# A change to a kernel

A Trainium2 kernel in raw Bass. Each change is traced through the code before it is run; then its result is given, and at the end why.

## The inputs

From the reference program:

~~~python
kernel_name = 'mk_pixart_resid_d2_seqx_r4_76b3ec'
~~~

The reference program's inputs, by name, type and shape:

~~~text
x: float32 [1, 2048, 256]
ctx_1024: float32 [1, 1601, 256]
condB_tau: float32 [1]
fside_BxS2_0: float32 [1, 1601]
condB_pt: float32 [1]
_lenS2: int32 [1]
L0_xcond_Wq: float32 [256, 256]
L0_xcond_bq: float32 [256]
L0_xcond_Wk: float32 [256, 256]
L0_xcond_bk: float32 [256]
L0_xcond_Wv: float32 [256, 256]
L0_xcond_bv: float32 [256]
L0_xcond_Wo: float32 [256, 256]
L0_xcond_bo: float32 [256]
L0_ffn_router_w: float32 [8, 256]
L0_ffn_router_b: float32 [8]
L0_ffn_expert_w: float32 [8, 256, 256]
L0_ffn_expert_b: float32 [8, 256]
L1_xcond_W_a: float32 [256, 256]
L1_xcond_W_c: float32 [256, 512]
L1_ffn_slot_init: float32 [64, 256]
L1_ffn_w1: float32 [512, 128]
L1_ffn_b1: float32 [128]
L1_ffn_w2: float32 [128, 64]
L1_ffn_b2: float32 [64]
L1_ffn_tau: float32 [1]
L1_ffn_Wih: float32 [768, 256]
L1_ffn_Whh: float32 [768, 256]
L1_ffn_bih: float32 [768]
L1_ffn_bhh: float32 [768]
L1_ffn_wq: float32 [256, 64]
L1_ffn_bq: float32 [64]
L1_ffn_wk: float32 [256, 64]
L1_ffn_bk: float32 [64]
L1_ffn_wv: float32 [256, 256]
L1_ffn_bv: float32 [256]
L1_ffn_ln_g: float32 [256]
L1_ffn_ln_b: float32 [256]
L1_ffn_wvp: float32 [256, 256]
L1_ffn_bvp: float32 [256]
L1_ffn_wo: float32 [256, 256]
L1_ffn_bo: float32 [256]
~~~

## The kernel

This version passes the check below. Parts that the changes do not touch are left out, as marked.

~~~python
from contextlib import ExitStack
import concourse.bass as bass
from concourse import mybir
F32 = mybir.dt.float32
BF16 = mybir.dt.bfloat16
I32 = mybir.dt.int32
ALU = mybir.AluOpType
ACT = mybir.ActivationFunctionType
AX = mybir.AxisListType
P = 128
T, D = 2048, 256
S = 1601
H, E = 16, 16
KT = D // P
CT = 512
NC = T // CT
TT = CT // P
HG = 4
NG = H // HG
ST = (S + P - 1) // P
LAST = S - (ST - 1) * P
NX = 8
NE = 2 * TT * NX // 4
W = 256
NS, TOPK = 64, 8
# ... lines 26 to 28 left out
QUARTER_START = [min(q * SPLIT, S - SPLIT) for q in range(QUARTERS)]
UNITS = TT * HG * QUARTERS
SLOTS = NG * ST
# ... lines 32 to 42 stand in the diff
JOB = {name: i for i, name in enumerate(JOBS)}
USES = len(JOBS) // 2
assert len(JOBS) % 2 == 0
def need(eng, sem, value):
    if not (isinstance(value, int) and value <= 0):
        eng.wait_ge(sem, value)
# ... lines 49 to 53 left out
def rows_of(st):
    return LAST if st == ST - 1 else P
def build(nc, io):
    with ExitStack() as ctx:
# ... lines 58 to 61 left out
        def sem(name):
            return ctx.enter_context(nc.semaphore(name))
        q_parts = nc.dram_tensor("q_parts", (3, D, T + CT), BF16, kind="Internal").ap()
        k_parts = nc.dram_tensor("k_parts", (3, D, S), BF16, kind="Internal").ap()
        x3_dram = nc.dram_tensor("x3", (T, D), F32, kind="Internal").ap().rearrange("(a p) d -> p a d", p=P)
        x_dram = io["x"].rearrange("(a p) d -> p a d", p=P)
        xres = sb("xres", [P, TT, D])
        kst_raw = sb("k_stack", [P, H * S // 2 + 8])
        kst = kst_raw[:, 0:H * S // 2].bitcast(BF16).rearrange("p (h s) -> p h s", h=H)
        qst = sb("q_stack", [P, NG, HG, CT], BF16)
        v_sb = sb("v_heads", [P, ST, H, 32])
        probs_raw = sb("probs", [P, 2 * HG * CT])
        probs = probs_raw[:].rearrange("p (b h t) -> p b h t", b=2, h=HG)
        ctxT = probs_raw[:, 0:KT * S].rearrange("p (k s) -> p k s", k=KT)
        expert_w = sb("expert_w", [P, KT, NX * D])
        wqkv = expert_w[:].rearrange("p k n -> p (k n)")[:, 0:3 * KT * D]\
            .rearrange("p (w k n) -> p w k n", w=3, k=KT)
        attc = sb("attn_chunk", [P, NG, CT])
        o_raw = sb("o_unnormed", [P, CT])
        z_sb = sb("z_sb", [P, CT])
# ... lines 82 to 90 stand in the diff
        work = sb("work", [P, TT, W])
        work2 = sb("work2", [P, TT, W])
        hT = sb("hT", [P, CT])
        q32 = work[:].rearrange("p t w -> p (t w)").rearrange("p (m n) -> p m n", m=2)
        rest = work2[:].rearrange("p t w -> p (t w)").rearrange("p (m n) -> p m n", m=2)
        ident = sb("ident", [P, P])
        z_pick = sb("z_pick", [P, HG])
        z_inv = sb("z_inv", [P, TT * HG])
        one = sb("one", [P, 1])
        iota_w = z_sb[:, W:2 * W]
        keep = sb("keep", [P, W])
        gauss = sb("gauss", [P, W])
        neg_mask = sb("neg_mask", [P, W])
        win_f = sb("win_f", [P, 8])
        win_i = sb("win_i", [P, 2], I32)
# ... lines 106 to 112 stand in the diff
        rw = sb("router_w", [P, KT, NX])
        rb = sb("router_b", [P, NX])
        rank = sb("rank", [P, NX])
        eb = sb("expert_b_tiles", [TT * NX, TT, D])
        bo0 = sb("bo0", [P, D])
        bv0 = z_sb[:, 0:D]
        b2 = sb("b2", [P, NS])
        b1 = sb("b1", [P, 1])
        hbias = sb("hbias", [P, 1])
        slotT = sb("slotT", [P, KT, NS])
        slot_mean = sb("slot_mean", [P, KT])
        qk_bias = sb("qk_bias", [P, 2, KT])
        tau = sb("tau", [P, 4])
        rtau = sb("rtau", [P, 2])
        q_flat = qst[:].rearrange("p g h t -> p (g h t)")
        delta3 = q_flat[0:H, 0:3 * S].rearrange("p (a s) -> p a s", a=3)
# ... lines 129 to 135 stand in the diff
        bst = sb("bst", [P, TT, 6])
        mv = sb("mv", [P, TT, 2])
        var_e = sb("var_e", [P, TT])
        rstd = sb("rstd", [P, TT])
        neg_half = sb("neg_half", [P, TT])
        eps = sb("eps", [P, TT])
# ... lines 142 to 152 left out
        slot_acc = sb("slot_acc", [NS, D + 1])
# ... lines 154 to 177 left out
        small = late(NS, 16)
        x_end = probs_raw[:].rearrange("p (a d) -> p a d", d=D)
        ps_e = [ps(f"ps_e{i}", [P, CT]) for i in range(2)]
# ... lines 181 to 189 stand in the diff
            max_ready max_taken mx_ready mT_ready mrow_ready
            qk_ready exp_done pv_done o_taken z_cols z_inverted z_repeated z_ready att_ready
            xres_ready lg8_ready ex8_ready gate_ready negmax_ready rowsum_ready a_ready x3_ready
            lg_ready elg_ready alpha_ready
            p_si p_siT_ps p_siT p_gi p_rz p_sig p_npre p_n p_snew p_snT_ps p_snT p_qkv p_qkT p_lg
# ... lines 195 to 200 stand in the diff
        bank_filled = [sem(f"bank_filled{b}") for b in range(2)]
        bank_taken = [sem(f"bank_taken{b}") for b in range(2)]
        def bank(job):
# ... lines 204 to 208 left out
        def wait_filled(eng, job, c):
            eng.wait_ge(bank_filled[JOB[job] % 2], USES * c + JOB[job] // 2 + 1)
        def taken(ins, job):
            ins.then_inc(bank_taken[JOB[job] % 2], 1)
        def wait_taken(eng, job, c):
# ... lines 214 to 220 stand in the diff
            (w2[:], io["w2"]),
# ... lines 222 to 230 stand in the diff
        eb_loads = [(eb[NX * t:NX * t + NX, t, :], io["expert_b"]) for t in range(TT)]
        slot_loads = [
            (wihT, io["WihT"].rearrange("(k p) n -> p k n", p=P)), (whhT, io["WhhT"].rearrange("(k p) n -> p k n", p=P)),
# ... lines 234 to 238 left out
            (ln_b, io["ln_b"].partition_broadcast(NS)), (b_vp, io["bvp"].partition_broadcast(NS)),
            (slot0, io["slot_init"]), (svo[NS:NS + 1, :], io["L1_bo"].unsqueeze(0)), (b_qk[:, 0:1], io["bq"].rearrange("(p a) -> p a", a=1)),
            (b_qk[:, 1:2], io["bk"].rearrange("(p a) -> p a", a=1)),
# ... lines 242 to 299 stand in the diff
            def load_m(g):
                for a in range(2):
                    sp.dma_start(qst[MAX_ROW + a:MAX_ROW + a + 1, g, :, :], mrow[:, a, :]).then_inc(m_loaded[g], 16)
            def store_x3(c):
                sp.wait_ge(s["x3_ready"], c + 1)
                sp.dma_start(x3_dram[:, bass.ds(c * TT, TT), :], xres[:]).then_inc(s["x3_stored"], 16)
            def chunk_loads(c, behind):
                for g in range(NG):
                    sp.wait_ge(s["mrow_ready"], NG * c + g + 2)
                    load_m((g + 1) % NG)
                    load_q(sp, (g + 3) % NG, c if g == 0 else c + 1)
                    if g == NG - 1:
# ... lines 312 to 314 left out
                        sp.dma_start(xres[:], x_dram[:, bass.ds(c * TT, TT), :]).then_inc(s["x_loaded"], 16)
# ... lines 316 to 320 left out
            for dst, src in slot_loads:
                sp.dma_start(dst, src).then_inc(s["ld_slot"], 16)
# ... lines 323 to 328 left out
            for g in range(NG):
                sp.wait_ge(q_loaded[g], 96 * (NC + (g < 3)))
            sp.wait_ge(m_loaded[0], 32 * (NC + 1))
            sp.wait_ge(s["out_stored"], 16 * NC)
# ... lines 333 to 369 stand in the diff
                z_wide = z_inv[:].unsqueeze(2).broadcast_to((P, TT * HG, 32))
                pool.tensor_tensor(z_sb[:].rearrange("p (a e) -> p a e", e=32), z_wide,
                                   one[:].unsqueeze(2).broadcast_to((P, TT * HG, 32)), ALU.mult)\
# ... lines 373 to 380 left out
            def chunk(c, first):
                for k in range(SLOTS):
                    g, st = k // ST, k % ST
# ... lines 384 to 394 left out
            pool.tensor_scalar(small[:, 9:10], small[:, 8:9], 1e-5, None, ALU.add)
            pool.drain()
# ... lines 397 to 433 stand in the diff
                for h in range(HG):
                    act.wait_ge(s["qk_ready"], SLOTS * HG * c + HG * k + h + 1)
                    act.activation(probs[0:n, k % 2, h, :], ps_e[h % 2][0:n, :], ACT.Exp).then_inc(s["exp_done"], 1)
            def take_o(c, g):
                act.wait_ge(s["pv_done"], SLOTS * c + ST * (g + 1))
                need(act, s["att_ready"], NG * c + g)
                act.copy(o_raw[:], ps_o[:]).then_inc(s["o_taken"], 1)
# ... lines 441 to 444 left out
            def behind(c, k):
                if k == 9:
                    take_xnT(("t1a", "t1b"), c)
                if k == 11:
                    act.wait_ge(s["lg8_ready"], c + 1)
                    act.activation(ex8[:], lg8[:], ACT.Exp).then_inc(s["ex8_ready"], 1)
# ... lines 451 to 455 left out
                if k == 32:
                    act.wait_ge(s["negmax_ready"], c + 1)
                    act.activation(tail[:], st4[:, 0, :], ACT.Exp, bias=neg_big[:, 0:1])
                    for t in range(TT):
                        last = act.activation(work2[:, t, :], work[:, t, :], ACT.Exp, bias=st4[:, 0, t:t + 1],
# ... lines 461 to 476 left out
                if k == 42:
                    act.wait_ge(s["lg_ready"], c + 1)
                    for t in range(TT):
                        last = act.activation(elg[:, t, :], lg[:, t, :], ACT.Exp, bias=st4[:, 1, t:t + 1])
                    last.then_inc(s["elg_ready"], 1)
# ... lines 482 to 484 left out
            def chunk(c, first):
                for k in range(SLOTS):
                    g, st = k // ST, k % ST
# ... lines 488 to 502 left out
            act.wait_ge(s["p_nmax"], 1)
            act.activation(att_s, ps_x[0:NS, 0:NS], ACT.Exp, bias=small[:, 2:3], scale=DQ ** -0.5,
# ... lines 505 to 563 stand in the diff
                if u == 0:
                    pe.wait_ge(q_loaded[j % NG], 96 * (c + j // NG + 1))
# ... lines 566 to 568 left out
                          start=True, stop=True).then_inc(s["max_ready"], 1)
            def max_rows(n1):
# ... lines 571 to 577 stand in the diff
            pe.wait_ge(s["ld_fill"], N_FILL)
            pe.wait_ge(s["ld_expert"], 32)
            def pv(c, k, half):
                cols = slice(CT // 2 * half, CT // 2 * (half + 1))
                g, st = k // ST % NG, k % ST
                n = rows_of(st)
                if half == 0:
                    if st == 0:
                        need(pe, s["o_taken"], NG * c + g)
                    pe.wait_ge(s["exp_done"], HG * (SLOTS * c + k + 1))
# ... lines 588 to 593 left out
            def z_columns(c, g):
                pe.wait_ge(s["o_taken"], NG * c + g + 1)
                pe.wait_ge(s["mrow_ready"], NG * c + g + 2)
# ... lines 597 to 718 left out
            def chunk(c, first):
                for k in range(SLOTS):
                    g, st = k // ST, k % ST
# ... lines 722 to 777 left out
            product(ps_m[0:NS, 3, 0:D], sT, wvs).then_inc(s["p_qkv"], 1)
            pe.wait_ge(s["p_qkT"], 1)
            pe.matmul(ps_x[0:NS, 0:NS], qkT[:, 0, :], qkT[:, 1, :], start=True, stop=True).then_inc(s["p_lg"], 1)
            pe.wait_ge(s["p_attn"], 1)
            pe.transpose(ps_x[0:NS, P:P + NS], att_s, ident[0:NS, 0:NS]).then_inc(s["p_attT_ps"], 1)
            pe.wait_ge(s["p_attT"], 1)
            pe.matmul(ps_m[0:NS, 0, 0:D], att_sT, comm, start=True, stop=True).then_inc(s["p_comm"], 1)
            transpose_slots(y_ln, "p_y", "p_yT_ps")
            pe.wait_ge(s["p_yT"], 1)
            product(ps_m[0:NS, 1, 0:D], sT, wvps).then_inc(s["p_sv"], 1)
            transpose_slots(vec, "p_svb", "p_svT_ps")
            pe.wait_ge(s["p_svT"], 1)
            product(ps_m[0:NS, 2, 0:D], sT, wos).then_inc(s["p_svo"], 1)
            pe.wait_ge(s["p_svo_sb"], 1)
            for c in range(NC):
                if c >= 2:
                    pe.wait_ge(s["out_ready"], c - 1)
                for t in range(TT):
                    mm = pe.matmul(ps_m[:, 2 * (c % 2) + t // 2, D * (t % 2):D * (t % 2) + D],
                                   alphaT[:, CT * c + P * t:CT * c + P * t + P], svo, start=True, stop=True)
                mm.then_inc(s["out_psum"], 1)
# ... lines 799 to 805 stand in the diff
            dve.tensor_copy(win_f[:, 4:5], win_i[:, 0:1])
            dve.tensor_scalar(rtau[:, 1:2], rtau[:, 0:1], -1.0, None, ALU.mult)
# ... lines 808 to 814 left out
            dve.tensor_copy(win_i[:, 1:2], win_f[:, 3:4]).then_inc(s["masks_ready"], 1)
            dve.tensor_scalar(rtau[:, 0:1], rtau[:, 0:1], 0.1, None, ALU.add)
            dve.drain()
# ... lines 818 to 883 stand in the diff
                col = TT * h + t
                dve.tensor_reduce(mx[:, q, col:col + 1], ps_m[:, u % 2, 0:SPLIT], AX.X, ALU.max)\
                   .then_inc(s["max_taken"], 1)
            def max_columns():
                dve.drain()
                dve.tensor_reduce(mxc[:], mx[:].rearrange("p q c -> p c q"), AX.X, ALU.max).then_inc(s["mx_ready"], 1)
                dve.drain()
            def max_out(n1):
# ... lines 892 to 894 left out
                dve.scalar_tensor_tensor(out=mrow[:, 1, :], in0=ps_x[0:HG * TT, 0:P], scalar=-1.0, in1=mrow[:, 0, :],
                                         op0=ALU.mult, op1=ALU.subtract).then_inc(s["mrow_ready"], 1)
# ... lines 897 to 901 left out
            def invert_z(c, g):
                dve.wait_ge(s["z_cols"], NG * c + g + 1)
                dve.reciprocal(z_inv[:], ps_x[:, 0:TT * HG]).then_inc(s["z_inverted"], 1)
# ... lines 905 to 924 stand in the diff
                    dve.drain()
                    if e % 2 == 0:
                        wait_filled(dve, f"e{i}", c)
                    last = dve.scalar_tensor_tensor(out=xb[:, t, :], in0=bank(f"e{i}")[:, D * (e % 2):D * (e % 2) + D],
# ... lines 929 to 931 left out
            def behind(c, k):
# ... lines 933 to 993 left out
                if k == 33:
# ... lines 995 to 1000 left out
                    for t in range(TT):
                        last = dve.scalar_tensor_tensor(out=work[:, t, :], in0=work2[:, t, :], scalar=st4[:, 6, t:t + 1],
# ... lines 1003 to 1138 left out
    z_pick = np.zeros((P, HG), np.float32)
# ... lines 1140 to 1162 left out
    io = {k: nc.dram_tensor(f"in_{k}", a.shape, _mybir.dt.from_np(a.dtype), kind="ExternalInput").ap() for k, a in arrays.items()}
# ... lines 1164 to 1167 left out
~~~

## The check

Each version is built for the chip and then run in the instruction-level simulator with its race detector on. The run must end, and the outputs must be finite and agree with the reference within bounds. A version can fail by a data race, a semaphore race, a deadlock, NaN or inf, wrong values, a read of memory that it has not written, or a refusal by the build. The simulator fills memory that was never written with NaN and refuses most reads of bytes that still belong to an earlier tile.

## Change 1, to the kernel above

~~~diff
--- before.py
+++ after.py
@@ -32,11 +32,14 @@
 LEAD = 14
 SHIFT = 1
 BIG = 1.0e9
-Q_PART = (0, 0, 1, 1, 0, 2)
-K_PART = (0, 1, 0, 1, 2, 0)
+PART_GROUPS = ((0, 0, 3), (3, 1, 2), (5, 2, 1))
 DELTA_ROW = 96
 MAX_ROW = 99
 ROWS = 101
+START = ([("L", 0), ("K", 0), ("T", 0), ("Q", 0), ("L", 1), ("K", 1)] + [("V", i) for i in range(4)] + [("K", 2)]
+         + [("V", i) for i in range(4, 8)] + [("K", 3)] + [("V", i) for i in range(8, ST)]
+         + [("T", 1), ("L", 2), ("Q", 1), ("M", 0), ("T", 2), ("L", 3), ("Q", 2), ("T", 3), ("W", 0), ("Q", 3)])
+BLOCKS = [step for step in START if step[0] in "KQ"]
 JOBS = (["y0", "y1", "t1a", "t1b", "router"] + [f"e{i}" for i in range(4)] + ["gateT"] + [f"e{i}" for i in range(4, 8)]
         + ["gb0", "gb1"] + [f"e{i}" for i in range(8, 16)]
         + ["t2a", "t2b", "score0", "score1", "aTa", "aTb", "z0", "z1", "t3a", "t3b", "h", "logits", "slots", "alphaT"])
@@ -82,9 +85,10 @@
         wo_pad = sb("wo_pad", [P, NG, D])
         alphaT_raw = sb("alphaT", [P, T])
         alphaT = alphaT_raw[0:NS + 1, :]
-        parts = alphaT_raw[:, 0:3 * CT].bitcast(BF16).rearrange("p (m a t) -> p m a t", m=2, a=3)
         xa = sb("xa", [P, TT, D])
         attc_flat = attc[:].rearrange("p g t -> p (g t)")
+        part_bufs = [raw[:, 0:3 * CT].bitcast(BF16).rearrange("p (m a t) -> p m a t", m=2, a=3)
+                     for raw in (alphaT_raw, attc_flat)]
         xb = sb("xb", [P, TT, D])
         xn = sb("xn", [P, TT, D + 1])
         xnT = sb("xnT", [P, KT, CT])
@@ -106,7 +110,7 @@
         enc_win = o_raw[:].rearrange("p (k w) -> p k w", k=KT)
         win_k = sb("win_k", [P, KT, W])
         win_v = sb("win_v", [P, KT, D])
-        wa_c = work2[:].rearrange("p t w -> p (t w)").rearrange("p (k n) -> p k n", k=KT * 2)
+        wa = attc_flat[:, 3 * CT:3 * CT + KT * D].rearrange("p (k n) -> p k n", k=KT)
         wc = sb("wc", [P, 2 * KT, D])
         w1 = sb("w1", [P, 2 * KT, DH])
         w2 = sb("w2", [DH, NS])
@@ -129,7 +133,7 @@
         delta_a = q_flat[0:H, 3 * S + 1:5 * S + 1].bitcast(F32)
         delta_b = expert_w[:].rearrange("p k n -> p (k n)")[0:H, 3 * KT * D:3 * KT * D + S]
         aT = work2[:].rearrange("p (k a) w -> p k (a w)", k=KT)
-        ones_sb = attc_flat[0:H, 0:1024].bitcast(BF16)
+        ones_sb = xres[:].rearrange("p t d -> p (t d)")[0:H, :].bitcast(BF16)
         mx = sb("mx", [P, QUARTERS, HG * TT])
         mxc = sb("mxc", [P, HG * TT])
         mrow = sb("mrow", [HG * TT, 2, P], BF16)
@@ -181,9 +185,9 @@
         ps_m = ps("ps_m", [P, 4, CT])
         ps_o = ps("ps_o", [P, CT])
         ps_x = ps("ps_x", [P, CT])
-        names = """ld_ctx ld_wqkv ld_const ld_cond ld_encwin ld_expert ld_delta ld_fill ld_k ld_slot ld_wac
+        names = """ld_const ld_early ld_cond ld_encwin ld_expert ld_delta ld_delta_k ld_ones ld_fill ld_k ld_slot
             x_loaded x3_stored x_end_loaded
-            fills_set consts_set scr_stored_a scr_stored_b delta_parts window_start masks_ready
+            fills_set consts_set v_ones_set q0_copied delta_parts window_start masks_ready
             blk_psum blk_hi blk_parts v_psum v_taken
             var_ready rstd_ready xn_ready xnT_psum xnT_ready
             win_psum win_copied hb_psum hb_ready mean_ready
@@ -195,6 +199,9 @@
             p_nmax p_exp p_attn p_attT_ps p_attT p_comm p_var p_rstd p_y p_yT_ps p_yT p_sv p_svb p_svT_ps p_svT
             p_svo p_svo_sb out_psum out_ready out_stored""".split()
         s = {n: sem(n) for n in names}
+        ctx_loaded = [sem(f"ctx_loaded{i}") for i in range(ST // 3)]
+        w_loaded = [sem(f"w_loaded{i}") for i in range(3)]
+        parts_stored = [[sem(f"parts_stored{b}_{m}") for m in range(KT)] for b in range(2)]
         q_loaded = [sem(f"q_loaded{g}") for g in range(NG)]
         m_loaded = [sem(f"m_loaded{g}") for g in range(NG)]
         x_start = [sem(f"x_start{i}") for i in range(2)]
@@ -214,7 +221,7 @@
             eng.wait_ge(bank_taken[JOB[job] % 2], USES * c + JOB[job] // 2 + 1)
         block = ctx.enter_context(nc.Block())
         const_loads = [
-            (ident[:], io["c_ident"]), (z_pick[:], io["c_zpick"]),
+            (z_pick[:], io["c_zpick"]),
             (iota_w[:], io["c_iota"].partition_broadcast(P)), (rank[:], io["c_rank"].partition_broadcast(P)),
             (wc[:], io["L1_W_cT"].rearrange("(k p) n -> p k n", p=P)),
             (w1[:], io["w1"].rearrange("(k p) n -> p k n", p=P)),
@@ -222,9 +229,10 @@
             (rw[:], io["router_wT"].rearrange("(k p) n -> p k n", p=P)),
             (rb[:], io["router_b"].partition_broadcast(P)),
             (bo0[:], io["L0_bo"].partition_broadcast(P)),
-            (bv0[:], io["L0_bv"].partition_broadcast(P)), (b2[:], io["b2"].partition_broadcast(P)),
+            (b2[:], io["b2"].partition_broadcast(P)),
             (b1[:], io["b1"].rearrange("(p a) -> p a", a=1)),
             (slotT[:], io["slot_initT"].rearrange("(k p) n -> p k n", p=P)),
+            (wa, io["L1_W_aT"].rearrange("(k p) n -> p k n", p=P)),
         ]
         wo_loads = [(wo_pad[32 * j:32 * j + E, :, :],
                      io["L0_WoT"].rearrange("(g j e) n -> j e g n", g=NG, j=HG)[j]) for j in range(HG)]
@@ -242,58 +250,80 @@
         ]
         N_CONST = 16 * len(const_loads)
         N_FILL = 16 * (len(wo_loads) + len(eb_loads))
-        KBLK = 2 * ((S + CT - 1) // CT)
         k_cols = [(i * CT, min(CT, S - i * CT)) for i in range((S + CT - 1) // CT)]
+        N_BLOCKS = len(BLOCKS)
+        def block_cols(kind, i):
+            return k_cols[i][1] if kind == "K" else CT
+        def wait_stored(eng, b, m):
+            eng.wait_ge(parts_stored[b % 2][m], 16 * (b // 2 + 1))
         def load_q(eng, g, chunk):
-            for j in range(6):
-                src = q_parts[Q_PART[j], HG * E * g:HG * E * (g + 1), bass.ds(chunk * CT, CT)]
-                eng.dma_start(qst[16 * j:16 * j + 16, g, :, :], src.rearrange("(h e) t -> e h t", h=HG))\
-                   .then_inc(q_loaded[g], 16)
+            for j, part, n in PART_GROUPS:
+                for i in range(n):
+                    src = q_parts[part, HG * E * g:HG * E * (g + 1), bass.ds(chunk * CT, CT)]
+                    eng.dma_start(qst[16 * (j + i):16 * (j + i) + 16, g, :, :], src.rearrange("(h e) t -> e h t", h=HG))\
+                       .then_inc(q_loaded[g], 16)
         @block.sync
         def _(sp):
-            sp.dma_start(ctxT, io["ctxT"].rearrange("(k p) s -> p k s", p=P)).then_inc(s["ld_ctx"], 16)
-            for i, name in enumerate(("L0_WkT", "L0_WvT", "L0_WqT")):
-                sp.dma_start(wqkv[:, i], io[name].rearrange("(k p) n -> p k n", p=P)).then_inc(s["ld_wqkv"], 16)
-            for c in range(2):
-                sp.dma_start((xa, xb)[c][:], x_dram[:, TT * c:TT * c + TT, :]).then_inc(x_start[c], 16)
+            def load_w(i, name):
+                sp.dma_start(wqkv[:, i], io[name].rearrange("(k p) n -> p k n", p=P)).then_inc(w_loaded[i], 16)
+            def load_ctx(i):
+                at_col, n = k_cols[i]
+                sp.dma_start(ctxT[:, :, at_col:at_col + n],
+                             io["ctxT"].rearrange("(k p) s -> p k s", p=P)[:, :, at_col:at_col + n])\
+                  .then_inc(ctx_loaded[i], 16)
+            sp.dma_start(xa[:], x_dram[:, 0:TT, :]).then_inc(x_start[0], 16)
+            load_w(0, "L0_WkT")
+            load_ctx(0)
+            load_w(2, "L0_WqT")
+            load_ctx(1)
+            load_w(1, "L0_WvT")
+            sp.dma_start(xb[:], x_dram[:, TT:2 * TT, :]).then_inc(x_start[1], 16)
+            load_ctx(2)
+            load_ctx(3)
             for dst, src in const_loads:
                 sp.dma_start(dst, src).then_inc(s["ld_const"], 16)
-            sp.wait_ge(s["fills_set"], 1)
-            for dst, src in wo_loads + eb_loads:
-                sp.dma_start(dst, src).then_inc(s["ld_fill"], 16)
             sp.wait_ge(s["consts_set"], 1)
             for r in (MAX_ROW, MAX_ROW + 1):
                 sp.dma_start(kst[r:r + 1, :, :], ones_sb[0:H, 0:S]).then_inc(s["ld_k"], 16)
             for g in range(NG):
-                sp.dma_start(qst[DELTA_ROW:DELTA_ROW + 3, g, :, :], ones_sb[0:3, :]).then_inc(s["ld_k"], 16)
-            for i, (at_col, n) in enumerate(k_cols):
+                sp.dma_start(qst[DELTA_ROW:DELTA_ROW + 3, g, :, :], ones_sb[0:3, :]).then_inc(s["ld_ones"], 16)
+            def store(b, kind, i):
+                at_col, n = k_cols[i] if kind == "K" else (CT * i, CT)
+                dst = k_parts if kind == "K" else q_parts
                 for m in range(KT):
-                    sp.wait_ge(s["blk_parts"], KT * i + m + 1)
+                    sp.wait_ge(s["blk_parts"], KT * b + m + 1)
+                    sp.dma_start(dst[:, P * m:P * m + P, at_col:at_col + n].rearrange("a p n -> p a n"),
+                                 part_bufs[b % 2][:, m, :, 0:n]).then_inc(parts_stored[b % 2][m], 16)
+            def gather_k(b, i):
+                at_col, n = k_cols[i]
+                for m in range(KT):
+                    wait_stored(sp, b, m)
+                for j, _, copies in PART_GROUPS:
+                    for a in range(copies):
+                        sp.dma_start(kst[16 * (j + a):16 * (j + a) + 16, :, at_col:at_col + n],
+                                     k_parts[a, :, at_col:at_col + n].rearrange("(h e) s -> e h s", h=H))\
+                          .then_inc(s["ld_k"], 16)
+            for b, (kind, i) in enumerate(BLOCKS):
+                store(b, kind, i)
+                if b and BLOCKS[b - 1][0] == "K":
+                    gather_k(b - 1, BLOCKS[b - 1][1])
+                if b == 4:
+                    sp.wait_ge(s["delta_parts"], 1)
                     for a in range(3):
-                        sp.dma_start(k_parts[a, P * m:P * m + P, at_col:at_col + n], parts[:, m, a, 0:n])\
-                          .then_inc(s["scr_stored_a" if m == 0 else "scr_stored_b"], 16)
-            sp.wait_ge(s["delta_parts"], 1)
-            for a in range(3):
-                sp.dma_start(kst[DELTA_ROW + a:DELTA_ROW + a + 1, :, :], delta3[:, a, :]).then_inc(s["ld_k"], 16)
-            sp.wait_ge(s["scr_stored_a"], 48 * len(k_cols))
-            sp.wait_ge(s["scr_stored_b"], 48 * len(k_cols))
-            for j in range(6):
-                sp.dma_start(kst[16 * j:16 * j + 16, :, :], k_parts[K_PART[j]].rearrange("(h e) s -> e h s", h=H))\
-                  .then_inc(s["ld_k"], 16)
-            with sp.Fori(0, NC) as c:
+                        sp.dma_start(kst[DELTA_ROW + a:DELTA_ROW + a + 1, :, :], delta3[:, a, :]).then_inc(s["ld_delta_k"], 16)
+                if b == 5:
+                    sp.wait_ge(s["ld_delta_k"], 48)
+                    for g in range(3):
+                        load_q(sp, g, 0)
+                    sp.dma_start(q_parts[:, :, T:T + CT], q_parts[:, :, 0:CT]).then_inc(s["q0_copied"], 16)
+            sp.wait_ge(s["fills_set"], 1)
+            for dst, src in wo_loads + eb_loads:
+                sp.dma_start(dst, src).then_inc(s["ld_fill"], 16)
+            for b in (N_BLOCKS - 2, N_BLOCKS - 1):
                 for m in range(KT):
-                    sp.wait_ge(s["blk_parts"], KBLK + 1 + m + KT * c)
-                    for a in range(3):
-                        sp.dma_start(q_parts[a, P * m:P * m + P, bass.ds(c * CT, CT)], parts[:, m, a, :])\
-                          .then_inc(s["scr_stored_a" if m == 0 else "scr_stored_b"], 16)
-            sp.wait_ge(s["scr_stored_a"], 48 * (len(k_cols) + NC))
-            sp.wait_ge(s["scr_stored_b"], 48 * (len(k_cols) + NC))
-            sp.dma_start(q_parts[:, :, T:T + CT], q_parts[:, :, 0:CT]).then_inc(s["scr_stored_a"], 16)
-            sp.wait_ge(s["ld_k"], 16 * (2 + NG + 3 + 6))
-            for g in range(3):
-                load_q(sp, g, 0)
-            sp.wait_ge(s["scr_stored_a"], 48 * (len(k_cols) + NC) + 16)
-            sp.wait_ge(s["blk_psum"], KBLK + KT * NC)
+                    wait_stored(sp, b, m)
+            sp.wait_ge(s["q0_copied"], 16)
+            sp.wait_ge(s["blk_psum"], KT * N_BLOCKS)
             for k in range(KT):
                 sp.dma_start(expert_w[:, k, :], io["expert_wT"][k]).then_inc(s["ld_expert"], 16)
             sp.wait_ge(s["mrow_ready"], 1)
@@ -333,37 +363,39 @@
         LN_SLOTS = (7, 28, 37)
         @block.gpsimd
         def _(pool):
-            pool.dma_start(tau[:, 0:1], io["condB_tau"].partition_broadcast(P)).then_inc(s["ld_cond"], 16)
-            pool.dma_start(win_f[:, 0:1], io["condB_pt"].partition_broadcast(P)).then_inc(s["ld_cond"], 16)
-            pool.dma_start(win_i[:, 0:1], io["lenS2"].partition_broadcast(P)).then_inc(s["ld_cond"], 16)
-            pool.dma_start(rtau[:, 0:1], io["L1_tau"].partition_broadcast(P)).then_inc(s["ld_cond"], 16)
-            for i, name in enumerate(("L0_bq", "L0_bk")):
-                pool.dma_start(qk_bias[:, i, :], io[name].rearrange("(k p) -> p k", p=P),
-                               allow_slow_non_contiguous=True).then_inc(s["ld_cond"], 16)
-            pool.dma_start(delta_a, io["fside"].partition_broadcast(H)).then_inc(s["ld_delta"], 16)
-            pool.memset(ones_sb, 1.0).then_inc(s["consts_set"], 1)
-            pool.memset(wo_pad[:], 0.0)
-            pool.memset(eb[:], 0.0).then_inc(s["fills_set"], 1)
             pool.memset(neg_half[:], -0.5)
             pool.memset(eps[:], 1e-5)
             pool.memset(one[:], 1.0)
             pool.memset(neg_big[:], -BIG)
-            pool.memset(v_sb[:], 1.0)
             pool.memset(xn[:, :, D:D + 1], 1.0)
-            pool.memset(slot_acc[:], 0.0).then_inc(s["consts_set"], 1)
-            pool.wait_ge(s["window_start"], 1)
-            w0 = pool.value_load(win_i[0:1, 1:2], min_val=0, max_val=S - W)
-            pool.dma_start(enc_win[:], io["ctxT"].rearrange("(k p) s -> p k s", p=P)[:, :, bass.ds(w0, W)])\
-                .then_inc(s["ld_encwin"], 16)
+            pool.memset(slot_acc[:], 0.0)
+            pool.memset(v_sb[:, :, :, E:32], 1.0).then_inc(s["v_ones_set"], 1)
             def rsqrt(n):
                 pool.wait_ge(s["var_ready"], n)
                 pool.tensor_tensor(var_e[:], mv[:, :, 1], eps[:], ALU.add)
                 pool.drain()
                 pool.tensor_tensor(rstd[:], var_e[:], neg_half[:], ALU.pow).then_inc(s["rstd_ready"], 1)
-            with pool.Fori(0, NC) as c:
-                rsqrt(c + 1)
-            pool.wait_ge(s["blk_parts"], KBLK + KT * NC)
-            pool.dma_start(wa_c[:, 0:KT, :], io["L1_W_aT"].rearrange("(k p) n -> p k n", p=P)).then_inc(s["ld_wac"], 16)
+            rsqrt(1)
+            pool.memset(ones_sb, 1.0).then_inc(s["consts_set"], 1)
+            pool.wait_ge(s["ld_delta"], 16)
+            pool.tensor_scalar(delta_a, delta_a, E ** -0.5, None, ALU.mult)
+            pool.drain()
+            pool.tensor_copy(delta3[:, 0, :], delta_a)
+            pool.drain()
+            pool.tensor_tensor(delta_b, delta_a, delta3[:, 0, :], ALU.subtract)
+            rsqrt(2)
+            pool.wait_ge(s["window_start"], 1)
+            w0 = pool.value_load(win_i[0:1, 1:2], min_val=0, max_val=S - W)
+            pool.dma_start(enc_win[:], io["ctxT"].rearrange("(k p) s -> p k s", p=P)[:, :, bass.ds(w0, W)])\
+                .then_inc(s["ld_encwin"], 16)
+            pool.drain()
+            pool.tensor_copy(delta3[:, 1, :], delta_b)
+            pool.drain()
+            pool.tensor_tensor(delta3[:, 2, :], delta_b, delta3[:, 1, :], ALU.subtract).then_inc(s["delta_parts"], 1)
+            pool.memset(wo_pad[:], 0.0)
+            pool.memset(eb[:], 0.0).then_inc(s["fills_set"], 1)
+            rsqrt(3)
+            rsqrt(4)
             pool.wait_ge(s["ld_const"], N_CONST)
             def repeat_z(c, g):
                 pool.wait_ge(s["z_inverted"], NG * c + g + 1)
@@ -397,37 +429,44 @@
             pool.tensor_tensor(small[:, 10:11], small[:, 9:10], neg_half[0:NS, 0:1], ALU.pow).then_inc(s["p_rstd"], 1)
         @block.scalar
         def _(act):
-            def block_split(b, m, n, which):
-                act.wait_ge(s["blk_psum"], b + 1)
-                act.activation(q32[:, m, 0:n], ps_e[m][:, 0:n], ACT.Identity,
-                               bias=qk_bias[:, which, m:m + 1], scale=tau[:, 2:3] if which == 0 else 1.0)
-                act.activation(parts[:, m, 0, 0:n], ps_e[m][:, 0:n], ACT.Identity,
-                               bias=qk_bias[:, which, m:m + 1], scale=tau[:, 2:3] if which == 0 else 1.0)\
-                   .then_inc(s["blk_hi"], 1)
-            def reuse_parts(m, stored, done):
-                act.wait_ge(s["scr_stored_a" if m == 0 else "scr_stored_b"], stored)
-                act.wait_ge(s["blk_parts"], done)
+            for dst, src in ((ident[:], io["c_ident"]), (bv0[:], io["L0_bv"].partition_broadcast(P))):
+                act.dma_start(dst, src).then_inc(s["ld_early"], 16)
+            act.dma_start(tau[:, 0:1], io["condB_tau"].partition_broadcast(P)).then_inc(s["ld_cond"], 16)
+            act.dma_start(win_f[:, 0:1], io["condB_pt"].partition_broadcast(P)).then_inc(s["ld_cond"], 16)
+            act.dma_start(win_i[:, 0:1], io["lenS2"].partition_broadcast(P)).then_inc(s["ld_cond"], 16)
+            act.dma_start(rtau[:, 0:1], io["L1_tau"].partition_broadcast(P)).then_inc(s["ld_cond"], 16)
+            for i, name in enumerate(("L0_bq", "L0_bk")):
+                act.dma_start(qk_bias[:, i, :], io[name].rearrange("(k p) -> p k", p=P),
+                              allow_slow_non_contiguous=True).then_inc(s["ld_cond"], 16)
+            act.dma_start(delta_a, io["fside"].partition_broadcast(H)).then_inc(s["ld_delta"], 16)
+            def block_hi(b, kind, i):
+                n = block_cols(kind, i)
+                bias, scale = (qk_bias[:, 1, :], 1.0) if kind == "K" else (qk_bias[:, 0, :], tau[:, 2:3])
+                for m in range(KT):
+                    act.wait_ge(s["blk_psum"], KT * b + m + 1)
+                    if b:
+                        act.wait_ge(s["blk_parts"], KT * (b - 1) + m + 1)
+                    act.activation(q32[:, m, 0:n], ps_e[m][:, 0:n], ACT.Identity, bias=bias[:, m:m + 1], scale=scale)
+                    if b >= 2:
+                        wait_stored(act, b - 2, m)
+                    act.activation(part_bufs[b % 2][:, m, 0, 0:n], ps_e[m][:, 0:n], ACT.Identity,
+                                   bias=bias[:, m:m + 1], scale=scale).then_inc(s["blk_hi"], 1)
             act.wait_ge(s["masks_ready"], 1)
-            for i, (_, n) in enumerate(k_cols):
-                for m in range(KT):
-                    if i:
-                        reuse_parts(m, 48 * i, KT * (i - 1) + m + 1)
-                    block_split(KT * i + m, m, n, 1)
-            act.wait_ge(s["masks_ready"], 2)
-            act.activation(gauss[:], iota_w[:], ACT.Exp, scale=-1.0 / 128.0)
-            def copy_xnT(n):
-                act.wait_ge(s["xnT_psum"], n)
-                act.copy(xnT[:], ps_m[:, 2:4, :]).then_inc(s["xnT_ready"], 1)
-            for c in range(NC):
-                copy_xnT(c + 1)
-                if c + 2 < NC:
-                    act.dma_start((xa, xb)[c % 2][:], x_dram[:, TT * (c + 2):TT * (c + 3), :]).then_inc(x_start[c % 2], 16)
-                for m in range(KT):
-                    reuse_parts(m, 48 * len(k_cols) + 48 * c, KBLK - 2 + m + 1 + KT * c)
-                    block_split(KBLK + m + KT * c, m, CT, 0)
-            act.wait_ge(s["win_psum"], 1)
-            act.copy(win_k[:], ps_m[:, 0:2, 0:W])
-            act.copy(win_v[:], ps_m[:, 2:4, 0:D]).then_inc(s["win_copied"], 1)
+            for kind, i in START:
+                if kind in "KQ":
+                    block_hi(BLOCKS.index((kind, i)), kind, i)
+                if kind == "T":
+                    act.wait_ge(s["xnT_psum"], i + 1)
+                    act.copy(xnT[:], ps_m[:, 2:4, :]).then_inc(s["xnT_ready"], 1)
+                if kind == "T" and i + 2 < NC:
+                    act.dma_start((xa, xb)[i % 2][:], x_dram[:, TT * (i + 2):TT * (i + 3), :]).then_inc(x_start[i % 2], 16)
+                if kind == "M":
+                    act.wait_ge(s["masks_ready"], 2)
+                    act.activation(gauss[:], iota_w[:], ACT.Exp, scale=-1.0 / 128.0)
+                if kind == "W":
+                    act.wait_ge(s["win_psum"], 1)
+                    act.copy(win_k[:], ps_x[:].rearrange("p (k w) -> p k w", k=KT))
+                    act.copy(win_v[:], ps_o[:].rearrange("p (k w) -> p k w", k=KT)).then_inc(s["win_copied"], 1)
             def exps(c, k):
                 n = rows_of(k % ST)
                 need(act, s["pv_done"], SLOTS * c + k - 1)
@@ -505,59 +544,64 @@
                            accum_out=small[:, 3:4]).then_inc(s["p_exp"], 1)
         @block.tensor
         def _(pe):
-            pe.wait_ge(s["ld_ctx"], 16)
-            pe.wait_ge(s["ld_wqkv"], 48)
-            for i, (col, n) in enumerate(k_cols):
+            def project(b, kind, i):
+                at_col, n = k_cols[i] if kind == "K" else (0, CT)
+                src, w = (ctxT, 0) if kind == "K" else (xnT, 2)
+                if i == 0:
+                    pe.wait_ge(w_loaded[w], 16)
+                if kind == "K":
+                    pe.wait_ge(ctx_loaded[i], 16)
+                else:
+                    pe.wait_ge(s["xnT_ready"], i + 1)
                 for m in range(KT):
-                    if i:
-                        pe.wait_ge(s["blk_hi"], KT * (i - 1) + m + 1)
+                    if b:
+                        pe.wait_ge(s["blk_hi"], KT * (b - 1) + m + 1)
                     for k in range(KT):
-                        mm = pe.matmul(ps_e[m][:, 0:n], wqkv[:, 0, k, P * m:P * m + P], ctxT[:, k, col:col + n],
+                        mm = pe.matmul(ps_e[m][:, 0:n], wqkv[:, w, k, P * m:P * m + P], src[:, k, at_col:at_col + n],
                                        start=(k == 0), stop=(k == KT - 1))
                     mm.then_inc(s["blk_psum"], 1)
-            for st in range(ST):
-                n = rows_of(st)
-                if st >= 2:
-                    pe.wait_ge(s["v_taken"], st - 1)
-                for k in range(KT):
-                    mm = pe.matmul(ps_m[0:n, st % 2, 0:D], ctxT[:, k, P * st:P * st + n], wqkv[:, 1, k, :],
-                                   start=(k == 0), stop=(k == KT - 1))
-                mm.then_inc(s["v_psum"], 1)
-            pe.wait_ge(s["ld_const"], N_CONST)
-            pe.wait_ge(s["mean_ready"], 1)
-            for k in range(KT):
-                mm = pe.matmul(ps_x[:, 0:1], w1[:, KT + k, :], slot_mean[:, k:k + 1], start=(k == 0), stop=(k == KT - 1))
-            mm.then_inc(s["hb_psum"], 1)
-            def transposes(n, bank=2):
-                pe.wait_ge(s["xn_ready"], n)
-                for k in range(KT):
-                    for t in range(TT):
-                        mm = pe.transpose(ps_m[:, bank + k, P * t:P * t + P], xn[:, t, P * k:P * k + P], ident[:])
-                mm.then_inc(s["xnT_psum"], 1)
-                pe.wait_ge(s["xnT_ready"], n)
-            with pe.Fori(0, NC) as c:
-                transposes(c + 1)
-                for m in range(KT):
-                    pe.wait_ge(s["blk_hi"], KBLK - 2 + m + 1 + KT * c)
+            pe.wait_ge(s["ld_early"], 32)
+            for kind, i in START:
+                if kind in "KQ":
+                    project(BLOCKS.index((kind, i)), kind, i)
+                if kind == "T":
+                    pe.wait_ge(s["xn_ready"], i + 1)
                     for k in range(KT):
-                        mm = pe.matmul(ps_e[m][:, :], wqkv[:, 2, k, P * m:P * m + P], xnT[:, k, :],
+                        for t in range(TT):
+                            mm = pe.transpose(ps_m[:, 2 + k, P * t:P * t + P], xn[:, t, P * k:P * k + P], ident[:])
+                    mm.then_inc(s["xnT_psum"], 1)
+                if kind == "V":
+                    n = rows_of(i)
+                    if i == 0:
+                        pe.wait_ge(w_loaded[1], 16)
+                    if i >= 2:
+                        pe.wait_ge(s["v_taken"], i - 1)
+                    for k in range(KT):
+                        mm = pe.matmul(ps_m[0:n, i % 2, 0:D], ctxT[:, k, P * i:P * i + n], wqkv[:, 1, k, :],
                                        start=(k == 0), stop=(k == KT - 1))
-                    mm.then_inc(s["blk_psum"], 1)
-            pe.wait_ge(s["ld_encwin"], 16)
-            pe.wait_ge(s["ld_wac"], 16)
+                    mm.then_inc(s["v_psum"], 1)
+                if kind == "M":
+                    pe.wait_ge(s["ld_const"], N_CONST)
+                    pe.wait_ge(s["mean_ready"], 1)
+                    for k in range(KT):
+                        mm = pe.matmul(ps_x[:, 0:1], w1[:, KT + k, :], slot_mean[:, k:k + 1],
+                                       start=(k == 0), stop=(k == KT - 1))
+                    mm.then_inc(s["hb_psum"], 1)
+                if kind == "W":
+                    pe.wait_ge(s["ld_encwin"], 16)
+                    pe.wait_ge(s["hb_ready"], 1)
+                    for m in range(KT):
+                        for k in range(KT):
+                            pe.matmul(ps_x[:, W * m:W * m + W], wa[:, k, P * m:P * m + P], enc_win[:, k, :],
+                                      start=(k == 0), stop=(k == KT - 1))
+                    for m in range(KT):
+                        for k in range(KT):
+                            mm = pe.matmul(ps_o[:, D * m:D * m + D], enc_win[:, k, P * m:P * m + P], wc[:, k, :],
+                                           start=(k == 0), stop=(k == KT - 1))
+                    mm.then_inc(s["win_psum"], 1)
+            pe.wait_ge(s["win_copied"], 1)
             pe.wait_ge(s["v_taken"], ST)
-            for m in range(KT):
-                for k in range(KT):
-                    pe.matmul(ps_m[:, m, 0:W], wa_c[:, k, P * m:P * m + P], enc_win[:, k, :],
-                              start=(k == 0), stop=(k == KT - 1))
-            for m in range(KT):
-                for k in range(KT):
-                    mm = pe.matmul(ps_m[:, 2 + m, 0:D], enc_win[:, k, P * m:P * m + P], wc[:, k, :],
-                                   start=(k == 0), stop=(k == KT - 1))
-            mm.then_inc(s["win_psum"], 1)
-            pe.wait_ge(s["win_copied"], 1)
-            pe.wait_ge(s["hb_ready"], 1)
-            pe.wait_ge(s["blk_hi"], KBLK + KT * NC)
+            pe.wait_ge(s["blk_hi"], KT * N_BLOCKS)
             def max_unit(u, c, j):
                 g, n1 = j % NG, NG * c + j
                 t, h, q = u // (QUARTERS * HG), (u // QUARTERS) % HG, u % QUARTERS
@@ -571,7 +615,9 @@
                 need(pe, s["att_ready"], n1 - 1)
                 pe.wait_ge(s["mx_ready"], n1 + 1)
                 pe.transpose(ps_x[0:HG * TT, 0:P], mxc[:], ident[:]).then_inc(s["mT_ready"], 1)
-            pe.wait_ge(s["ld_k"], 16 * (2 + NG + 3 + 6))
+            pe.wait_ge(s["ld_k"], 16 * (2 + 6 * len(k_cols)))
+            pe.wait_ge(s["ld_delta_k"], 48)
+            pe.wait_ge(s["ld_ones"], 16 * NG)
             for v in range(UNITS + LEAD):
                 max_unit(v % UNITS, 0, v // UNITS)
             max_rows(0)
@@ -799,7 +845,6 @@
         @block.vector
         def _(dve):
             dve.wait_ge(s["ld_cond"], 96)
-            dve.wait_ge(s["ld_const"], N_CONST)
             scale = E ** -0.5
             dve.tensor_scalar(tau[:, 2:3], tau[:, 0:1], scale, None, ALU.mult)
             dve.tensor_scalar(win_f[:, 2:3], win_f[:, 0:1], -float(W // 2), 0.0, ALU.add, ALU.max)
@@ -818,66 +863,69 @@
             dve.tensor_copy(win_f[:, 7:8], win_i[:, 1:2]).then_inc(s["window_start"], 1)
             dve.reciprocal(rtau[:, 1:2], rtau[:, 0:1])
             dve.drain()
-            dve.tensor_scalar(iota_w[:], iota_w[:], win_f[:, 7:8], None, ALU.add)
-            dve.drain()
-            dve.tensor_scalar(keep[:], iota_w[:], win_f[:, 5:6], None, ALU.is_ge)
-            dve.tensor_scalar(gauss[:], iota_w[:], win_f[:, 6:7], None, ALU.is_le)
-            dve.tensor_scalar(iota_w[:], iota_w[:], win_f[:, 0:1], None, ALU.subtract)
-            dve.drain()
-            dve.tensor_tensor(keep[:], keep[:], gauss[:], ALU.mult)
-            dve.drain()
-            dve.tensor_scalar(neg_mask[:], keep[:], -1.0, BIG, ALU.add, ALU.mult)
-            dve.tensor_tensor(iota_w[:], iota_w[:], iota_w[:], ALU.mult).then_inc(s["masks_ready"], 1)
-            dve.tensor_reduce(slot_mean[:], slotT[:], AX.X, ALU.add)
-            dve.drain()
-            dve.tensor_scalar(slot_mean[:], slot_mean[:], 1.0 / NS, None, ALU.mult).then_inc(s["mean_ready"], 1)
-            dve.wait_ge(s["ld_delta"], 16)
-            dve.tensor_scalar(delta_a, delta_a, scale, None, ALU.mult)
-            dve.drain()
-            dve.tensor_copy(delta3[:, 0, :], delta_a)
-            dve.drain()
-            dve.tensor_tensor(delta_b, delta_a, delta3[:, 0, :], ALU.subtract)
-            dve.drain()
-            dve.tensor_copy(delta3[:, 1, :], delta_b)
-            dve.drain()
-            dve.tensor_tensor(delta3[:, 2, :], delta_b, delta3[:, 1, :], ALU.subtract).then_inc(s["delta_parts"], 1)
-            def split(b, m, n):
-                dve.wait_ge(s["blk_hi"], b + 1)
-                dve.tensor_tensor(rest[:, m, 0:n], q32[:, m, 0:n], parts[:, m, 0, 0:n], ALU.subtract)
-                dve.drain()
-                dve.tensor_copy(parts[:, m, 1, 0:n], rest[:, m, 0:n])
-                dve.drain()
-                dve.tensor_tensor(parts[:, m, 2, 0:n], rest[:, m, 0:n], parts[:, m, 1, 0:n], ALU.subtract)\
-                   .then_inc(s["blk_parts"], 1)
-            for i, (_, n) in enumerate(k_cols):
+            def split(b, kind, i):
+                n = block_cols(kind, i)
+                parts = part_bufs[b % 2]
                 for m in range(KT):
-                    split(KT * i + m, m, n)
-            dve.wait_ge(s["consts_set"], 2)
-            for st in range(ST):
+                    dve.wait_ge(s["blk_hi"], KT * b + m + 1)
+                    dve.tensor_tensor(rest[:, m, 0:n], q32[:, m, 0:n], parts[:, m, 0, 0:n], ALU.subtract)
+                    dve.drain()
+                    dve.tensor_copy(parts[:, m, 1, 0:n], rest[:, m, 0:n])
+                    dve.drain()
+                    dve.tensor_tensor(parts[:, m, 2, 0:n], rest[:, m, 0:n], parts[:, m, 1, 0:n], ALU.subtract)\
+                       .then_inc(s["blk_parts"], 1)
+            def take_v(st):
                 n = rows_of(st)
                 dve.wait_ge(s["v_psum"], st + 1)
                 dve.tensor_tensor(v_sb[0:n, st, :, 0:E], ps_m[0:n, st % 2, 0:D].rearrange("p (h e) -> p h e", h=H),
                                   bv0[0:n, :].rearrange("p (h e) -> p h e", h=H), ALU.add).then_inc(s["v_taken"], 1)
-            dve.wait_ge(s["hb_psum"], 1)
-            dve.tensor_tensor(hbias[:], ps_x[:, 0:1], b1[:], ALU.add).then_inc(s["hb_ready"], 1)
-            def layernorm(src, n):
+            def masks():
+                dve.wait_ge(s["ld_const"], N_CONST)
+                dve.tensor_scalar(iota_w[:], iota_w[:], win_f[:, 7:8], None, ALU.add)
+                dve.tensor_reduce(slot_mean[:], slotT[:], AX.X, ALU.add)
+                dve.drain()
+                dve.tensor_scalar(slot_mean[:], slot_mean[:], 1.0 / NS, None, ALU.mult).then_inc(s["mean_ready"], 1)
+                dve.tensor_scalar(keep[:], iota_w[:], win_f[:, 5:6], None, ALU.is_ge)
+                dve.tensor_scalar(gauss[:], iota_w[:], win_f[:, 6:7], None, ALU.is_le)
+                dve.tensor_scalar(iota_w[:], iota_w[:], win_f[:, 0:1], None, ALU.subtract)
+                dve.drain()
+                dve.tensor_tensor(keep[:], keep[:], gauss[:], ALU.mult)
+                dve.drain()
+                dve.tensor_scalar(neg_mask[:], keep[:], -1.0, BIG, ALU.add, ALU.mult)
+                dve.tensor_tensor(iota_w[:], iota_w[:], iota_w[:], ALU.mult).then_inc(s["masks_ready"], 1)
+            def stats(src):
                 dve.drain()
                 for t in range(TT):
-                    dve.bn_stats(bst[:, t, :], src(t))
+                    dve.bn_stats(bst[:, t, :], src[:, t, :])
                 dve.drain()
                 for t in range(TT):
                     last = dve.bn_aggr(mv[:, t, :], bst[:, t, :])
                 last.then_inc(s["var_ready"], 1)
+            def normal(src, n):
                 dve.wait_ge(s["rstd_ready"], n)
                 for t in range(TT):
-                    last = dve.tensor_scalar(xn[:, t, 0:D], src(t), mv[:, t, 0:1], rstd[:, t:t + 1], ALU.subtract, ALU.mult)
+                    last = dve.tensor_scalar(xn[:, t, 0:D], src[:, t, :], mv[:, t, 0:1], rstd[:, t:t + 1],
+                                             ALU.subtract, ALU.mult)
                 last.then_inc(s["xn_ready"], 1)
-            for c in range(NC):
-                x_chunk = (xa, xb)[c % 2]
-                dve.wait_ge(x_start[c % 2], 16 * (c // 2 + 1))
-                layernorm(lambda t: x_chunk[:, t, :], c + 1)
-                for m in range(KT):
-                    split(KBLK + m + KT * c, m, CT)
+            for kind, i in START:
+                if kind in "KQ":
+                    split(BLOCKS.index((kind, i)), kind, i)
+                if kind == "L":
+                    x_chunk = (xa, xb)[i % 2]
+                    dve.wait_ge(x_start[i % 2], 16 * (i // 2 + 1))
+                    stats(x_chunk)
+                    if i:
+                        dve.wait_ge(s["xnT_psum"], i)
+                    normal(x_chunk, i + 1)
+                if kind == "V":
+                    if i == 0:
+                        dve.wait_ge(s["v_ones_set"], 1)
+                        dve.wait_ge(s["ld_early"], 32)
+                    take_v(i)
+                if kind == "M":
+                    masks()
+                    dve.wait_ge(s["hb_psum"], 1)
+                    dve.tensor_tensor(hbias[:], ps_x[:, 0:1], b1[:], ALU.add).then_inc(s["hb_ready"], 1)
             def take_max(u, n1):
                 t, h, q = u // (QUARTERS * HG), (u // QUARTERS) % HG, u % QUARTERS
                 dve.wait_ge(s["max_ready"], UNITS * n1 + u + 1)
@@ -905,20 +953,6 @@
             def normalise(c, g):
                 dve.wait_ge(s["z_ready"], NG * c + g + 1)
                 dve.tensor_tensor(attc[:, g % NG, :], o_raw[:], ps_x[:], ALU.mult).then_inc(s["att_ready"], 1)
-            def stats(src):
-                dve.drain()
-                for t in range(TT):
-                    dve.bn_stats(bst[:, t, :], src[:, t, :])
-                dve.drain()
-                for t in range(TT):
-                    last = dve.bn_aggr(mv[:, t, :], bst[:, t, :])
-                last.then_inc(s["var_ready"], 1)
-            def normal(src, n):
-                dve.wait_ge(s["rstd_ready"], n)
-                for t in range(TT):
-                    last = dve.tensor_scalar(xn[:, t, 0:D], src[:, t, :], mv[:, t, 0:1], rstd[:, t:t + 1],
-                                             ALU.subtract, ALU.mult)
-                last.then_inc(s["xn_ready"], 1)
             def take_experts(i, c):
                 t, j = i // 4, i % 4
                 for e in (2 * j, 2 * j + 1):
~~~

### Trace

**1. The hunks, in diff order.**
- Tables: `PART_GROUPS`, `START` and `BLOCKS` replace `Q_PART` and `K_PART`.
- Buffers: `part_bufs` in `alphaT_raw` and `attc_flat`; `wa` in `attc_flat[1536:2048]`; `ones_sb` in `xres`.
- Semaphores: `ctx_loaded`, `w_loaded`, `parts_stored[b%2][m]`, `ld_early`, `ld_delta_k`, `ld_ones`, `v_ones_set` and `q0_copied` are new. `ld_ctx`, `ld_wqkv`, `ld_wac` and `scr_stored_*` go.
- Loads: `ident` and `bv0` leave `const_loads`, and `wa` joins it.
- Sync: sliced context loads, a store loop over blocks, K gathers by column block, and an early `load_q`.
- GpSimd: new memset order, `rsqrt` unrolled, and the delta split moved here.
- Scalar: early DMAs, `block_hi`, and a walk over `START`.
- Tensor: `project`, T, V, M, W steps. `ps_m` banks 0/1 serve V, banks 2/3 serve T, and `ps_x`/`ps_o` serve W.
- Vector: the `ld_const` and `consts_set` waits are removed; `split`, `take_v`, `masks`, `stats` and `normal` follow `START`.

**2. Sizes.** `k_cols` is 512, 512, 512, 65. `BLOCKS` is K0, Q0, K1, K2, K3, Q1, Q2, Q3, so `N_BLOCKS` = 8. A part buffer needs 2·3·512 bf16 = 1536 fp32 columns. `attc_flat` has 2048 columns and `wa` takes 1536..2047, so they are disjoint. `ones_sb` gives 2048 bf16 and 1601 are read. `ST // 3` = 4 context semaphores match the four slices.

**3. Can a `parts_stored` wait be met by the wrong store?** Block 2 waits for block 0 at 16. Store 2 is issued only after `blk_parts` of block 2, which follows that wait. Block 7 waits for 16·(5//2+1) = 48, which is stores 1, 3 and 5. At most one store per semaphore is outstanding beyond those already proven, so each value has one meaning. The last waits are 64 on both parities.

**4. Is Q0 in DRAM before `load_q(sp, g, 0)` at b = 5?** The gather of K2 at b = 4 waits for `parts_stored[1][m]` ≥ 32. Only stores 1 and 3 have been issued there, so 32 proves that both landed. Q0 is block 1, and `wait_stored` closes the question.

**5. Delta bytes in `qst`.** `delta3` uses columns 0..4802 and `delta_a` 4804..8005, on partitions 0..15. The early `load_q` overwrites these. Sync waits for `delta_parts` before copying the rows out and for `ld_delta_k` ≥ 48 before `load_q`. `delta_b` is last read by the instruction that raises `delta_parts`, long before the expert load. The GpSimd chain drains between each write and read; `rsqrt(2)` and a further drain stand after `delta_b`.

**6. PSUM reuse.** T1 comes after Q0, which waited for `xnT_ready` 1. T2 comes after Q1, and T3 after Q2. V at i ≥ 2 waits for `v_taken` i-1. `hb_ready` precedes W on `ps_x`. `ps_e[m]` is rewritten only after `blk_hi` of the previous block. The two groups per bank in W run one after the other, so the second `start` clears only finished bits.

**7. `xn`, `xnT` and x chunks.** `normal(L i)` waits for `xnT_psum` ≥ i, so `xn` is not rewritten under a transpose. Scalar copies T1 after the Q0 `blk_psum`, and T3 after Q2. The reload of `xa` follows `xnT_psum` 1, hence `xn_ready` 1, hence the last read of `xa`.

**8. Deadlock.** Three engines walk the same `START`. At M, Tensor waits for `mean_ready`, which Vector raises inside `masks()` before it waits for `hb_psum`. Scalar's first wait, `masks_ready` 1, still has the increment in the unchanged window code. Sync waits for `consts_set` after the x load that L0 needs. No cycle appears.

**9. Counts before the main loop.** `ld_k`: 2 + 6·4 = 26 DMAs, wait 16·26. `ld_delta_k` 48 and `ld_ones` 64 match. `xres` is loaded for the chunks after `mrow_ready`, behind Tensor's `ld_ones` and `ld_k` waits.

**10. V tiles.** The memset now covers only `v_sb[:, :, :, E:32]` and `take_v` writes 0..E for rows 0..n. In tile 12, rows 65..127 of the head columns stay unwritten. The body of `pv` is left out; it computes `n = rows_of(st)`, and Scalar writes `probs[0:n]` only, so a read of n rows is what the printed lines suggest.

**11. Removed waits on Vector.** Among the waits gone before the first layernorm are `ld_const`, `ld_delta` and `consts_set` ≥ 2. `iota_w`, `slotT` and `b1` are now covered by the wait in `masks()`, and `bv0` by `ld_early`. What else did `consts_set` 2 order? It was raised by the last GpSimd memset, Vector waited for it before `layernorm`, and GpSimd's `rsqrt` waited for `var_ready`. The old chain was: memset `eps`, `consts_set` 2, Vector, `var_ready`, GpSimd reads `eps`.

**12. That chain in the new code.** GpSimd runs `pool.memset(eps[:], 1e-5)`, five more memsets, then `rsqrt(1)`: `pool.wait_ge(s["var_ready"], 1)` and `pool.tensor_tensor(var_e[:], mv[:, :, 1], eps[:], ALU.add)`. Does Vector wait for GpSimd before raising `var_ready` 1? Its waits are `ld_cond` (Scalar DMAs) and `x_start[0]` (a Sync DMA). `v_ones_set` is waited for only at V0, later. So `var_ready` carries nothing from GpSimd.

**13. Does a drain close it?** The only drain in `rsqrt` comes after the read of `eps`; it protects `var_e` and `neg_half`. Between the `eps` memset and its read stand no drain and no wait that covers the memset. The Trainium skill's GPSIMD page says that completion does not hold back the next Pool instruction, and warns specifically of reads across cores; here each core reads its own partitions, so stale bytes on silicon are not established. The kernel, however, puts a drain or a semaphore round trip between every other printed write and the read that depends on it on Vector and GpSimd, which fits a race detector that does not accept program order for a write followed by a read.

**14. Other constants.** `neg_half` is read after a drain. `one` is read in `repeat_z`, after many drains. `neg_big` is read by Scalar long after later GpSimd increments. Only `eps` at `rsqrt(1)` is exposed.

**15. Weighing.** Counts, DRAM ordering, banks and deadlock all close. What remains is the unordered write and read of `eps` on GpSimd, present on every schedule and met in the first layernorm. The forecast is a reported data race; the doubt is whether the detector orders same-engine GpSimd accesses to the same partitions.

Verdict before the run: it fails with a data race (chance of passing: 40 in 100).

### Result

The version failed with a data race.

~~~text
RaceCondition: Single-core race (core 0)
READ(eps) without proper synchronization with prior op WRITE(eps) which is Pool instruction #6, but this READ is only synchronized with Pool instructions through #4.
Prior Instruction I-387 :  PL Memset out=[dt.float32@eps_set:[[4, 128], [1, 4]]] mode=Const constant=925353388 
Current Instruction I-394 :  PL TensorTensor wait:S[var_ready]>=1 out=[dt.float32@var_e_set:[[4, 128], [1, 4]]] in=[dt.float32@mv_set+1:[[8, 128], [2, 4]], dt.float32@eps_set:[[4, 128], [1, 4]]] op=AluOpType.add 
~~~

## Trying a fix

Steps 11 to 13 found it: the READ(eps) is I-394, the TensorTensor behind `var_ready` in `rsqrt(1)`; the WRITE(eps) is I-387, Pool instruction #6, while ordering reaches only #4. A drain on GpSimd before `rsqrt(1)` supplies the missing order without restoring the removed Vector wait.

~~~diff
--- before.py
+++ after.py
@@ -376,4 +376,5 @@
                 pool.drain()
                 pool.tensor_tensor(rstd[:], var_e[:], neg_half[:], ALU.pow).then_inc(s["rstd_ready"], 1)
+            pool.drain()
             rsqrt(1)
             pool.memset(ones_sb, 1.0).then_inc(s["consts_set"], 1)
~~~

The drain stands after every opening memset and before `rsqrt(1)`, so the write of `eps` is complete when it is read; later calls inherit that order. It waits on no other engine and changes no count, so it adds no deadlock. The remaining doubt is a second fault that the early stop hid, such as an access in the left-out body of `pv` to the rows of `v_sb` that are no longer filled. Chance of passing: 82 in 100.

The patched version passed the check.

The run confirms that `pool.drain()` before `rsqrt(1)` cures the fault for the check; the patched version was not run on a chip. The check also finds no second fault behind the first, so the doubt about `v_sb`, which rested on the left-out body of `pv`, did not come true in the simulator. The patch keeps the whole change and adds only an order on GpSimd's own queue. The printed code shows no other place to mend.

## Why change 1 failed

The rule comes from the message: for the race detector, program order on the Pool queue does not order a read behind an earlier write, so a drain or a wait on a covering semaphore is needed. Before the change, the `slot_acc` memset's increment and Vector's `consts_set` wait brought that order back.

Both `eps` operands start at partition 0, so each Q7 core reads its own writes. The hazard that the Trainium skill's GPSIMD page describes, a read of bytes that a different core wrote, does not arise here.

On a chip. Only the checker objects to this; by the code and the pages no harm to the result on a chip follows (not run).

The trace in hindsight. The forecast was right. Steps 11 and 12 decided it, and they hold: the lost `consts_set` chain, then the finding that "`var_ready` carries nothing from GpSimd". One detail of step 2 is false: it says that 1601 of the 2048 bf16 in `ones_sb` are read. Only the `kst` fills read 1601; the `qst` fills read `ones_sb[0:3, :]`, all 2048. That still fits, so the forecast does not change.

Step 13 left open whether the detector accepts same-queue order on GpSimd. The message settles that: it does not, even for the same partitions. Step 10 rested on the left-out body of `pv`, and step 9 partly on left-out loads. The patched version keeps those lines, and its pass shows no fault there in the simulator.

To carry over. When a change moves a consumer earlier or drops another engine's wait, check whether that wait was also carrying an engine's own earlier writes back to it. On GpSimd, look for a drain or a wait on a covering semaphore between a constant's memset and its first read.
